# A change to a kernel

A Trainium2 kernel in raw Bass. Each change is traced through the code before it is run; then its result is given, and at the end why.

## The kernel

This version passes the check below. Parts that the changes do not touch are left out, as marked.

~~~python
from contextlib import ExitStack
import concourse.bass as bass
from concourse import mybir
P = 128
F32 = mybir.dt.float32
BF16 = mybir.dt.bfloat16
ALU = mybir.AluOpType
ACT = mybir.ActivationFunctionType
AX = mybir.AxisListType
LN_EPS = 1e-5
RMS_EPS = 1e-6
QUANT_EPS = 1e-6
N_HEADS = 4
EXP_LN = "natural_log_exp_and_others"
# ... lines 15 to 21 stand in the diff
    STATE = d["m0_Alog"].shape[2]
    HALVES = d["m0_Alog"].shape[0]
    FFN_H = d["gateT"].shape[1]
    FB = (FFN_H + P - 1) // P
    FFN_ROWS = [min(P, FFN_H - P * j) for j in range(FB)]
    MH = d["fcT"].shape[1] // P
    E = d["w1"].shape[0]
    MOE_H = d["w2"].shape[1]
    MB = MOE_H // P
    QB = T // P
# ... lines 32 to 37 stand in the diff
        def sb(name, shape, dt=F32):
            return ctx.enter_context(nc.sbuf_tensor(name, shape, dt))
        bank = ctx.enter_context(nc.psum_tensor("bank", [P, 8, T], F32))
        sems = {}
# ... lines 42 to 47 left out
        ident = sb("ident", [P, P])
        center = sb("center", [P, P])
        mean_d = sb("mean_d", [P, P])
        mean_h = sb("mean_h", [P, P])
# ... lines 52 to 59 stand in the diff
        one_col = sb("one_col", [P, 1])
        M = []
        for m in range(2):
            M.append(dict(
# ... lines 64 to 75 left out
        wgate = sb("wgate", [P, FFN_H])
        wup = sb("wup", [P, FFN_H])
        wdown = sb("wdown", [P, FB, D])
        fc = sb("fc", [P, MH * P])
        proj = sb("proj", [P, MH, D])
        lnw = sb("lnw", [P, MH])
        lnb = sb("lnb", [P, MH])
# ... lines 83 to 89 stand in the diff
        xl = sb("xl", [P, T])
        xn = [sb(f"xn{m}", [P, PAD + T]) for m in range(2)]
        rstd_m = sb("rstd_m", [P, T])
        xs = sb("xs", [P, HALVES, T])
# ... lines 94 to 98 left out
        delta = sb("delta", [P, HALVES, T])
        du = sb("du", [P, HALVES, T])
        yd = du
        dbu = sb("dbu", [P, 2, HALVES, T])
        hst = sb("hst", [P, 2, HALVES, T])
        sp_abs, sp_max = hst[:, 0], hst[:, 1]
        hc = sb("hc", [P, 4, HALVES, T])
        csb = sb("csb", [P, 2, T])
        winx = [hst[:, 0, 0, 0:HALVES * P], hst[:, 1, 0, 0:HALVES * P]]
        xkeep = sb("xkeep", [P, T])
        h0 = sb("h0", [P, T])
        nrm = sb("nrm", [P, T])
# ... lines 111 to 119 left out
        gs = sb("gs", [P, 4, T])
        gc = sb("gc", [P, 4, T])
        prob, probT = gs, gc
        x1 = sb("x1", [P, T])
# ... lines 124 to 142 stand in the diff
        MBANK, DBANK = 0, 6
        GROUPS, n = [], 0
        while n < STATE:
            size = 2 if n % PAIR_EVERY == 0 and n + 1 < STATE else 1
            GROUPS.append(tuple(range(n, n + size)))
            n += size
        GROUP_OF = [g for g, group in enumerate(GROUPS) for _ in group]
        PAIRS_UP_TO = [sum(len(x) == 2 for x in GROUPS[:g + 1]) for g in range(len(GROUPS))]
# ... lines 151 to 157 stand in the diff
                ("conv", 2), ("z", 2), ("xs", 2), ("zs", 2), ("proj", 1), ("dtrows", 1),
                ("hi", 1), ("rest", 1), ("mid", 1), ("midcopy", 1), ("lo", 1), ("dtp", 2),
                ("spabs", 2), ("spmax", 2), ("spexp", 1), ("spln", 1), ("delta", 1), ("du", 1),
# ... lines 161 to 166 left out
                ("attT", 1), ("o_mm", 1), ("h1", 1),
                ("gate_mm", FB), ("up_mm", FB), ("gs", FB), ("gu", FB), ("down_mm", 1),
# ... lines 169 to 182 stand in the diff
        def seq(t, k):
            return t[:, k, :] if isinstance(k, int) else t[:, bass.ds(k, 1), :].rearrange("p o t -> p (o t)")
        early, late = [], []
        early += [(dst[:], d[key]) for dst, key in ((center, "center"), (mean_d, "mean_d"), (norm_m, "norm_m"))]
        for m in range(2):
# ... lines 188 to 193 left out
            early.append((M[m]["wdt"][:], d[f"m{m}_dtT"]))
            early.append((M[m]["db"][:], d[f"m{m}_db"]))
            early.append((M[m]["A"][:], d[f"m{m}_Alog"].rearrange("h p n -> p h n")))
            early.append((M[m]["dskip"][:], d[f"m{m}_D"]))
# ... lines 198 to 210 stand in the diff
        @block.sync
        def _(sp):
            def load_x(k):
                sp.dma_start(xin[:], d["xT"][bass.ds(k, 1), :, :].rearrange("o p t -> (o p) t")) \
                    .then_inc(sems["x_loaded"], 16)
            load_x(0)
            for dst, src in early:
# ... lines 218 to 231 stand in the diff
                if step == 3:
                    pool.wait_ge(sems["ffn_res"], nth(k, "ffn_res"))
                    pool.tensor_tensor(x1[:], nrm[:], xkeep[:], ALU.add).then_inc(sems["x1"], 1)
            def mamba(c, side):
                for step in range(HEAD):
                    side(step)
                for n in range(STATE):
# ... lines 239 to 243 left out
                    pool.tensor_tensor(hc[:, n % 4], hst[:, n % 2],
                                       csb[:, n % 2:n % 2 + 1, :].to_broadcast([P, HALVES, T]),
                                       ALU.mult).then_inc(sems["hc"], 1)
                    if len(GROUPS[GROUP_OF[n]]) == 2 and GROUPS[GROUP_OF[n]][1] == n:
                        pool.wait_ge(sems["hc"], nth(c, "hc", n + 1))
                        pool.tensor_tensor(hc[:, (n - 1) % 4], hc[:, (n - 1) % 4], hc[:, n % 4], ALU.add) \
                            .then_inc(sems["pair"], 1)
            mamba(0, lambda step: None)
            with pool.Fori(1, SEQS) as k:
                mamba(2 * k - 1, lambda step: ff_side(k - 1, step))
# ... lines 254 to 259 stand in the diff
            act.wait_ge(sems["early_loaded"], 16 * len(early))
            for m in range(2):
                act.activation(M[m]["A"][:], M[m]["A"][:], ACT.Exp).then_inc(sems["setup_act"], 1)
            act.wait_ge(sems["setup_dve"], 1)
            def inverse_root(norm, i, var_bank, eps, tile):
                act.wait_ge(sems[norm + "_var"], nth(i, norm + "_var"))
                act.activation(tile[:], bank[:, var_bank, :], ACT.Ln, bias=eps[:]).then_inc(sems[norm + "_logged"], 1)
                act.wait_ge(sems[norm + "_logged"], nth(i, norm + "_logged"))
                act.activation(tile[:], tile[:], ACT.Exp, scale=-0.5).then_inc(sems[norm + "_rstd"], 1)
            def head_norm(c, m, k):
                act.wait_ge(sems["ln_centered"], nth(c, "ln_centered"))
                act.activation(rstd_m[:], bank[:, 0, :], ACT.Square).then_inc(sems["ln_squared"], 1)
                inverse_root("ln", c, 1, eps_ln, rstd_m)
                if m == 0:
                    act.wait_ge(sems["ln_done"], nth(c, "ln_done"))
                    act.activation(rstd_m[:], xl[:], ACT.Square).then_inc(sems["rms_squared"], 1)
                    inverse_root("rms", k, 1, eps_rms, rstd_m)
            def head_silu(c, m, follows):
                for h in range(HALVES):
# ... lines 279 to 281 left out
                    act.activation(xs[:, h], bank[:, 2 + h, :], ACT.Silu, bias=M[m]["cb"][:, h:h + 1]) \
                        .then_inc(sems["xs"], 1)
# ... lines 284 to 289 left out
            def mamba(c, m, side, follower=None):
# ... lines 291 to 313 left out
                act.wait_ge(sems["delta"], nth(c, "delta"))
                act.wait_ge(sems["spmax"], nth(c, "spmax", 2))
                for n in range(STATE):
                    for h in range(HALVES):
                        if n >= 1:
                            act.wait_ge(sems["scan"], nth(c, "scan", 2 * n - 1 + h))
                        act.activation(bank[:, 2 + h, :], delta[:, h], ACT.Exp,
                                       scale=w["A"][:, h, n:n + 1]).then_inc(sems["dA"], 1)
                    act.wait_ge(sems["cbc"], nth(c, "cbc", n + 1))
                    if n >= 2:
                        act.wait_ge(sems["hc"], nth(c, "hc", n - 1))
# ... lines 325 to 329 left out
            def attention_side(k, step):
                if step == 0:
                    act.wait_ge(sems["res"], nth(side_res(k), "res"))
                    act.activation(rstd_d[:], h0[:], ACT.Square).then_inc(sems["dn_squared"], 1)
                    act.activation(xkeep[:], xin[:], ACT.Copy).then_inc(sems["xkeep"], 1)
# ... lines 335 to 343 left out
                if 0 <= i < TILES:
# ... lines 345 to 349 left out
                    act.activation(prob[:, i % 2, 0:keys], bank[:, DBANK + i % 2, 0:keys], ACT.Exp,
                                   bias=nmax[:, i:i + 1], accum_out=psums[:, j, h:h + 1]) \
# ... lines 352 to 369 left out
            def ff_side(k, step):
# ... lines 371 to 378 left out
                            .then_inc(sems["gs"], 1)
# ... lines 380 to 385 left out
                if step == 8:
                    for j in range(MH):
                        act.wait_ge(sems["fc_mm"], nth(k, "fc_mm", j + 1))
                        act.activation(gs[:, j], bank[:, DBANK + j % 2, :], ACT.Gelu).then_inc(sems["gelu"], 1)
                    act.preload_act_table_set(EXP_LN)
                if step == 12:
                    act.wait_ge(sems["gcen"], nth(k, "gcen"))
                    act.activation(gs[:], gc[:], ACT.Square).then_inc(sems["dn_squared"], 1)
# ... lines 394 to 410 left out
            slot_pair(SEQS - 1, True)
            for step in range(SIDE_STEPS):
                ff_side(SEQS - 1, step)
# ... lines 414 to 439 stand in the diff
            dve.memset(eps_rms[:], RMS_EPS)
            dve.memset(ones[:], 1.0)
# ... lines 442 to 445 left out
            for m in range(2):
# ... lines 447 to 449 left out
                dve.tensor_tensor(w["cw"][:], w["cw"][:], winx[m].unsqueeze(1).to_broadcast([P, TAPS, HALVES * P]),
                                  ALU.mult).then_inc(sems["folded"], 1)
            def ternary_weights():
                dve.wait_ge(sems["late_loaded"], 16 * len(late))
                last = [1]
                def step_done(ins):
                    ins.then_inc(sems["setup_dve"], 1)
                    last[0] += 1
                    dve.wait_ge(sems["setup_dve"], last[0])
# ... lines 459 to 475 left out
                dve.wait_ge(sems["ln_rstd"], nth(c, "ln_rstd"))
                dve.tensor_tensor(xl[:] if m == 0 else xn[1][:, PAD:], bank[:, 0, :], rstd_m[:], ALU.mult) \
                    .then_inc(sems["ln_done"], 1)
# ... lines 479 to 483 left out
            def mamba(c, m, k, side, follower=None):
# ... lines 485 to 503 left out
                dve.tensor_tensor(delta[:], sp_max, sp_abs, ALU.add).then_inc(sems["delta"], 1)
                dve.wait_ge(sems["delta"], nth(c, "delta"))
                dve.tensor_tensor(du[:], delta[:], xs[:], ALU.mult).then_inc(sems["du"], 1)
                side(4)
                side(5)
                dve.wait_ge(sems["du"], nth(c, "du"))
# ... lines 510 to 522 left out
                        dve.wait_ge(sems["hc"], nth(c, "hc", n - 1))
# ... lines 524 to 539 left out
                dst, res = (h0[:], xl[:]) if m == 0 else (seq(x3, k), x2[:])
                dve.tensor_tensor(dst, bank[:, 1, :], res, ALU.add).then_inc(sems["res"], 1)
# ... lines 542 to 565 left out
            def ff_side(k, step):
# ... lines 567 to 572 left out
                        dve.wait_ge(sems["gs"], nth(k, "gs", j + 1))
# ... lines 574 to 582 left out
                if step == 11:
                    dve.wait_ge(sems["gmean"], nth(k, "gmean"))
                    dve.tensor_tensor(gc[:], gs[:], bank[:, DBANK:DBANK + 1, :].to_broadcast([P, MH, T]),
                                      ALU.subtract).then_inc(sems["gcen"], 1)
                if step == 15:
                    dve.wait_ge(sems["pj_mm"], nth(k, "pj_mm"))
                    dve.wait_ge(sems["dn_rstd"], nth(4 * k + 3, "dn_rstd"))
                    dve.tensor_tensor(h1[:], bank[:, DBANK, :], rstd_d[:], ALU.mult).then_inc(sems["pj_scaled"], 1)
# ... lines 591 to 605 left out
            with dve.Fori(1, SEQS - 1) as k:
                slot_pair(k, False)
            slot_pair(SEQS - 1, True)
            for step in range(SIDE_STEPS):
# ... lines 610 to 656 stand in the diff
                return pe.matmul(dst, lhsT, rhs, start=start, stop=stop)
            def ternary_weights():
                pe.wait_ge(sems["setup_dve"], 3)
                pe.wait_ge(sems["res"], 1)
                mm(bank[:, 0, 0:2], ones[:], absr[:]).then_inc(sems["setup_pe"], 1)
                pe.wait_ge(sems["setup_dve"], SETUP_DONE[0] - 1)
                for j in range(MH):
                    last = mm(bank[:, 0, 2:3], proj[:, j, :], lnb[:, j:j + 1], j == 0, j == MH - 1)
                last.then_inc(sems["setup_pe"], 1)
                pe.wait_ge(sems["setup_dve"], SETUP_DONE[0])
            def variance(norm, i, dst_bank, tile):
                pe.wait_ge(sems[norm + "_squared"], nth(i, norm + "_squared"))
                mm(bank[:, dst_bank, :], mean_d[:], tile[:]).then_inc(sems[norm + "_var"], 1)
            def head_norm(c, m, k):
                if m == 0:
                    pe.wait_ge(sems["x_loaded"], nth(k, "x_loaded", 16))
                else:
                    pe.wait_ge(sems["x2"], nth(k, "x2"))
                mm(bank[:, 0, :], center[:], (xin if m == 0 else x2)[:]).then_inc(sems["ln_centered"], 1)
                variance("ln", c, 1, rstd_m)
            def head_conv(c, m, k, follows):
# ... lines 678 to 681 left out
                    pe.wait_ge(sems["ln_done"], nth(c, "ln_done"))
                for h in range(HALVES):
                    for tap in range(TAPS):
                        last = mm(bank[:, 2 + h, :], M[m]["cw"][:, tap, P * h:P * h + P], xn[m][:, tap:tap + T],
# ... lines 686 to 691 left out
            def mamba(c, m, k, side, late_side, follower=None):
# ... lines 693 to 698 left out
                for h in range(HALVES):
                    pe.wait_ge(sems["xs"], nth(c, "xs", h + 1))
                    last = mm(bank[0:rows, 0, :], w["wx"][:, h, :], xs[:, h], h == 0, h == HALVES - 1)
# ... lines 702 to 721 left out
                def accumulate(g):
                    first = GROUPS[g][0]
                    if len(GROUPS[g]) == 2:
                        pe.wait_ge(sems["pair"], nth(c, "pair", PAIRS_UP_TO[g]))
                    else:
                        pe.wait_ge(sems["hc"], nth(c, "hc", first + 1))
                    for h in range(HALVES):
                        last = mm(bank[:, 4 + h, :], ident[:], hc[:, first % 4, h], g == 0, g == len(GROUPS) - 1)
# ... lines 730 to 774 left out
            def attention_late(k, step):
# ... lines 776 to 794 left out
                if step == SIDE_STEPS - 1:
                    pe.wait_ge(sems["att"], nth(k, "att"))
                    for j in range(QB):
                        last = pe.transpose(bank[:, DBANK, P * j:P * j + P], att[:, j, :], ident[:])
# ... lines 799 to 801 left out
            def ff_side(k, step):
# ... lines 803 to 808 left out
                            pe.wait_ge(sems["gs"], nth(k, "gs", j - 1))
# ... lines 810 to 814 left out
                            pe.wait_ge(sems["gs"], nth(k, "gs", j + 2))
# ... lines 816 to 819 left out
                if step == 3:
                    for j, rows in enumerate(FFN_ROWS):
                        pe.wait_ge(sems["gu"], nth(k, "gu", max(j + 1, 2)))
                        last = mm(bank[:, DBANK, :], wdown[0:rows, j, :], gc[0:rows, j], j == 0, j == FB - 1)
# ... lines 824 to 837 left out
                if step == 10:
                    pe.wait_ge(sems["gelu"], nth(k, "gelu", MH))
                    for j in range(MH):
                        last = mm(bank[:, DBANK, :], mean_h[:], gs[:, j], j == 0, j == MH - 1)
                    last.then_inc(sems["gmean"], 1)
                if step == 13:
                    pe.wait_ge(sems["dn_squared"], nth(4 * k + 3, "dn_squared"))
                    for j in range(MH):
                        last = mm(bank[:, DBANK + 1, :], mean_h[:], gs[:, j], j == 0, j == MH - 1)
                    last.then_inc(sems["dn_var"], 1)
                if step == 14:
                    for j in range(MH):
                        last = mm(bank[:, DBANK, :], projw[:, j, :], gc[:, j], j == 0, j == MH - 1)
                    last.then_inc(sems["pj_mm"], 1)
# ... lines 852 to 870 left out
            for step in range(SIDE_STEPS):
                ff_side(SEQS - 1, step)
            pe.wait_ge(sems["res"], nth(2 * SEQS - 2, "res"))
            head_norm(2 * SEQS - 1, 1, SEQS - 1)
# ... lines 875 to 914 stand in the diff
    from concourse import mybir
    from concourse.bass_utils import run_bass_kernel_spmd
    a = {k: np.asarray(v) for k, v in a.items()}
    x = a["L0_attn_x"]
    SEQS, T, D = x.shape
    f32 = np.float32
    half_cols = lambda v: v.reshape(2, 128).T
    STATE, E, QB, BCR = 16, 8, T // 128, 32
    xp = a["L0_attn_x_proj_w"]
    eye = np.eye(128, dtype=f32)
    pick = np.zeros((3 * BCR, BCR, 128), f32)
# ... lines 926 to 934 stand in the diff
    put = {
        "xT": x.transpose(0, 2, 1),
# ... lines 937 to 944 stand in the diff
        "m0_cb": half_cols(a["L0_attn_conv_b"]), "m0_wx": xp.T, "m0_dtT": a["L0_attn_dt_w"].T,
        "m0_db": half_cols(a["L0_attn_dt_b"]), "m0_Alog": a["L0_attn_A_log"].reshape(2, 128, STATE),
# ... lines 947 to 959 left out
    for name in ("pick", "ident16", "causal"):
        put[name] = put[name].astype(ml_dtypes.bfloat16)
    nc = bacc.Bacc("TRN2", target_bir_lowering=False, num_devices=1)
    arrays, dram = {}, {}
    for name, v in put.items():
# ... lines 965 to 971 stand in the diff
~~~

## The check

Each version is built for the chip and then run in the instruction-level simulator with its race detector on. The run must end, and the outputs must be finite and agree with the reference within bounds. A version can fail by a data race, a semaphore race, a deadlock, NaN or inf, wrong values, a read of memory that it has not written, or a refusal by the build. The simulator fills memory that was never written with NaN and refuses most reads of bytes that still belong to an earlier tile.

## Change 1, to the kernel above

~~~diff
--- before.py
+++ after.py
@@ -15,7 +15,7 @@
 PAIR_EVERY = 3
 PER = {}
 SETUP_DONE = []
-def build(nc, d, out):
+def build(nc, d, sorted_rows, out):
     SEQS, D, T = d["xT"].shape
     TAPS = d["m0_cw"].shape[0]
     PAD = TAPS - 1
@@ -32,6 +32,10 @@
     HD = D // N_HEADS
     SCALE = float(HD) ** -0.5
     BCR = 2 * STATE
+    G = SEQS * QB
+    NT = d["blank"].shape[0] // P
+    ROW = d["blank"].shape[1]
+    MEAN, RSTD, PROB, TOKEN = D, D + 1, D + 2, D + 3
     DTR = {0: 1, 1: d["m1_dtT"].shape[0]}
     assert D == P and T == 512 and HALVES == 2
     with ExitStack() as ctx:
@@ -52,8 +56,12 @@
         ones = sb("ones", [P, P])
         causal = sb("causal", [P, P], BF16)
         pick = sb("pick", [3 * BCR, BCR, P], BF16)
-        eminus = sb("eminus", [P, QB, E])
-        rowpick = sb("rowpick", [E, E, P])
+        eminus = sb("eminus", [P, E])
+        token_id = sb("token_id", [P, G])
+        earlier = sb("earlier", [P, P])
+        new_expert = sb("new_expert", [P, E, G])
+        tile_starts = sb("tile_starts", [P, G])
+        tile_id = sb("tile_id", [P, NT])
         ident16 = sb("ident16", [P, P], BF16)
         eps_ln = sb("eps_ln", [P, 1])
         eps_rms = sb("eps_rms", [P, 1])
@@ -83,7 +91,7 @@
         projw = sb("projw", [P, MH, D])
         projb = sb("projb", [P, 1])
         router = sb("router", [P, E])
-        router_b = sb("router_b", [1, E])
+        router_b = sb("router_b", [P, E])
         w1 = sb("w1", [P, E, 2 * MOE_H])
         w2 = sb("w2", [P, E, MB, D])
         xin = sb("xin", [P, T])
@@ -124,19 +132,34 @@
         att = x1[:].rearrange("p (j n) -> p j n", j=QB)
         x2 = sb("x2", [P, T])
         x3 = sb("x3", [P, SEQS, T])
-        n3 = nrm
-        lg = sb("lg", [P, QB, E])
-        lmax = sb("lmax", [P, QB])
-        le = sb("le", [P, QB, E])
-        lsum = sb("lsum", [P, QB])
-        lprob = sb("lprob", [P, QB])
-        eqm = sb("eqm", [P, QB, E])
-        cand = sb("cand", [P, QB, E])
-        first = sb("first", [P, QB])
-        onehot = sb("onehot", [P, QB, E])
-        gate = sb("gate", [P, QB, E])
-        gateT = sb("gateT", [E, T])
-        gbc, es, eg, ey = hst[:, 0], hst[:, 1], delta, du
+        router_c = sb("router_c", [P, E])
+        stats = sb("stats", [P, G, 6])
+        meanvar = sb("meanvar", [P, G, 2])
+        lg = sb("lg", [P, G, E])
+        lmax = sb("lmax", [P, G])
+        le = sb("le", [P, G, E])
+        lsum = sb("lsum", [P, G])
+        cand = sb("cand", [P, G, E])
+        first = sb("first", [P, G])
+        onehot = sb("onehot", [P, E, G])
+        upto = sb("upto", [P, E, G])
+        place = sb("place", [P, E, G])
+        starts = sb("starts", [P, E, G])
+        tiles_of = sb("tiles_of", [P, E])
+        tiles_upto = sb("tiles_upto", [P, E])
+        tiles_before = sb("tiles_before", [P, E])
+        row_f = sb("row_f", [P, G])
+        row_of = sb("row_of", [P, G], mybir.dt.uint32)
+        past = sb("past", [P, NT, E])
+        expert_f = sb("expert_f", [P, NT])
+        expert_of = sb("expert_of", [P, NT], mybir.dt.int32)
+        target = sb("target", [P, 2], mybir.dt.uint32)
+        trows = hc[:].rearrange("p a h t -> p (a h t)")[:, 0:G * ROW].rearrange("p (g w) -> p g w", w=ROW)
+        srows = hc[:].rearrange("p a h t -> p (a h t)")[:, 0:NT * ROW].rearrange("p (g w) -> p g w", w=ROW)
+        nrow = gs[:, 0, 0:2 * D].rearrange("p (s n) -> p s n", s=2)
+        xT = gs[:, 1, 0:2 * P].rearrange("p (s n) -> p s n", s=2)
+        orow = gs[:, 2, 0:2 * D].rearrange("p (s n) -> p s n", s=2)
+        es, ey, eyT = delta, du, xs
         absr = sb("absr", [P, 2])
         thr = sb("thr", [P, 4])
         qtmp, qtmp2 = x1, x2
@@ -151,7 +174,7 @@
         TILES = N_HEADS * QB
         for name, per in (
                 ("early_loaded", 0), ("late_loaded", 0), ("folded", 0), ("setup_dve", 0), ("setup_act", 0), ("setup_pe", 0),
-                ("x_loaded", 16), ("out_stored", 16), ("xkeep", 1), ("outs_ready", 1),
+                ("x_loaded", 16), ("even_stored", 16), ("odd_stored", 16), ("xkeep", 1),
                 ("ln_centered", 1), ("ln_squared", 1), ("ln_var", 1), ("ln_logged", 1), ("ln_rstd", 1), ("ln_done", 1),
                 ("rms_squared", 1), ("rms_var", 1), ("rms_logged", 1), ("rms_rstd", 1), ("rms_done", 1),
                 ("dn_squared", 1), ("dn_var", 1), ("dn_logged", 1), ("dn_rstd", 1), ("dn_done", 1), ("dn_centered", 1),
@@ -169,14 +192,19 @@
                 ("ffn_res", 1), ("x1", 1),
                 ("fc_mm", MH), ("gelu", MH), ("gmean", 1), ("gcen", 1), ("pj_mm", 1), ("pj_scaled", 1),
                 ("x2", 1),
-                ("logit_mm", 1), ("lmax", 1), ("lsub", 1), ("lexp", 1), ("lsum", 1), ("lprob", 1),
-                ("eqm", 1), ("cand", 1), ("first", 1), ("onehot", 1), ("gate", 1), ("gateT_mm", 1),
-                ("gateT", 1), ("gbc_mm", E), ("gbc", E), ("ea_mm", E * MB), ("eg_mm", E * MB),
-                ("es", E * MB), ("eg", E * MB), ("ey", E * MB), ("ew2", E * MB)):
+("router_mm", 1), ("router_c", 1), ("xrow_mm", SEQS), ("xrow", SEQS), ("logit_mm", 1), ("stats", G),
+                ("meanvar", G), ("mlog", 1), ("rstd", 1), ("lscaled", 1), ("lbiased", 1), ("lmax", 1), ("lsub", 1),
+                ("lexp", 1), ("lsum", 1), ("eqm", 1), ("cand", 1), ("first", 1), ("onehot", 1), ("count_mm", 1),
+                ("route", 0), ("rows_made", 0), ("row_of", 1), ("experts", 1), ("scattered", 16), ("blanked", 16),
+                ("srows_first", 16), ("srows_rest", 16),
+                ("nrow", 1), ("xT_mm", 1), ("xT", 1), ("ea_mm", 1), ("eg_mm", 1), ("es", 1), ("ey", 1),
+                ("eyT_mm", 1), ("eyT", 1), ("down_e", 1), ("target", 1), ("orow", 1)):
             PER[name] = per
             sems[name] = ctx.enter_context(nc.semaphore(name))
         def nth(i, name, k=1):
             return i * PER[name] + k
+        STORED = ("even_stored", "odd_stored")
+        FIRST_TILES = 4
         HEAD = 6
         SIDE_STEPS = HEAD + STATE
         TILE0 = 3
@@ -198,13 +226,15 @@
             early.append((M[m]["wo"][:], d[f"m{m}_wo"].rearrange("(h p) n -> p h n", p=P)))
         early += [(pick[:], d["pick"]), (ident[:], d["ident"])]
         late += [(dst[:], d[key]) for dst, key in (
-            (mean_h, "mean_h"), (causal, "causal"), (ident16, "ident16"), (eminus, "eminus"), (rowpick, "rowpick"),
+            (mean_h, "mean_h"), (causal, "causal"), (ident16, "ident16"), (eminus, "eminus"), (token_id, "token_id"),
+            (earlier, "earlier"), (new_expert, "new_expert"), (tile_starts, "tile_starts"), (tile_id, "tile_id"),
             (norm_a, "norm_a"), (norm_f, "norm_f"), (wq, "qT"), (wk, "kT"), (wv, "vT"), (wo, "oT"),
-            (wgate, "gateT"), (wup, "upT"), (fc, "fcT"), (router, "router"), (router_b, "router_b"),
+            (wgate, "gateT"), (wup, "upT"), (fc, "fcT"), (router, "router"),
             (lnw, "lnw"), (lnb, "lnb"))]
         for j, rows in enumerate(FFN_ROWS):
             late.append((wdown[0:rows, j, :], d["downT"][P * j:P * j + rows, :]))
         late.append((proj[:], d["projT"].rearrange("(j p) n -> p j n", p=P)))
+        late.append((router_b[:], d["router_b"].to_broadcast([P, E])))
         late.append((w1[:], d["w1"].rearrange("e p n -> p e n")))
         late.append((w2[:], d["w2"].rearrange("e (j p) n -> p e j n", p=P)))
         block = ctx.enter_context(nc.Block())
@@ -218,14 +248,14 @@
                 sp.dma_start(dst, src).then_inc(sems["early_loaded"], 16)
             for dst, src in late:
                 sp.dma_start(dst, src).then_inc(sems["late_loaded"], 16)
+            sp.dma_start(sorted_rows, d["blank"]).then_inc(sems["blanked"], 16)
             with sp.Fori(1, SEQS) as k:
                 sp.wait_ge(sems["xkeep"], nth(k - 1, "xkeep"))
                 load_x(k)
-            with sp.Fori(0, SEQS) as b:
-                sp.wait_ge(sems["outs_ready"], nth(b, "outs_ready"))
-                sp.dma_start(out[bass.ds(b, 1), :, :].rearrange("o p t -> (o p) t"), seq(x3, b)) \
-                    .then_inc(sems["out_stored"], 16)
-            sp.wait_ge(sems["out_stored"], 16 * SEQS)
+            sp.wait_ge(sems["scattered"], nth(0, "scattered", 16 * G))
+            by_tile = sorted_rows.rearrange("(i p) w -> p i w", p=P)
+            sp.dma_start(srows[:, 0:FIRST_TILES, :], by_tile[:, 0:FIRST_TILES, :]).then_inc(sems["srows_first"], 16)
+            sp.dma_start(srows[:, FIRST_TILES:, :], by_tile[:, FIRST_TILES:, :]).then_inc(sems["srows_rest"], 16)
         @block.gpsimd
         def _(pool):
             def ff_side(k, step):
@@ -254,6 +284,18 @@
                 mamba(2 * k, lambda step: None)
             ff_side(SEQS - 1, 3)
             mamba(2 * SEQS - 1, lambda step: None)
+            pool.wait_ge(sems["blanked"], 16)
+            pool.wait_ge(sems["rows_made"], 5)
+            pool.wait_ge(sems["row_of"], 1)
+            for g in range(G):
+                pool.indirect_dma_start(sorted_rows, bass.IndirectOffsetOnAxis(row_of[:, g:g + 1], 0),
+                                        trows[:, g, :], None).then_inc(sems["scattered"], 16)
+            for i in range(NT):
+                pool.wait_ge(sems["orow"], nth(i, "orow"))
+                pool.indirect_dma_start(out, bass.IndirectOffsetOnAxis(target[:, i % 2:i % 2 + 1], 0),
+                                        orow[:, i % 2, :], None).then_inc(sems[STORED[i % 2]], 16)
+            pool.wait_ge(sems["even_stored"], 16 * NT // 2)
+            pool.wait_ge(sems["odd_stored"], 16 * NT // 2)
         @block.scalar
         def _(act):
             act.preload_act_table_set(EXP_LN)
@@ -414,26 +456,50 @@
             head_norm(2 * SEQS - 1, 1, SEQS - 1)
             head_silu(2 * SEQS - 1, 1, True)
             mamba(2 * SEQS - 1, 1, lambda step: None)
-            with act.Fori(0, SEQS) as b:
-                act.preload_act_table_set(EXP_LN)
-                act.wait_ge(sems["ln_centered"], nth(b + 2 * SEQS, "ln_centered"))
-                act.activation(rstd_m[:], bank[:, 0, :], ACT.Square).then_inc(sems["ln_squared"], 1)
-                inverse_root("ln", b + 2 * SEQS, 1, eps_ln, rstd_m)
-                act.wait_ge(sems["lsub"], nth(b, "lsub"))
-                act.activation(le[:], lg[:], ACT.Exp).then_inc(sems["lexp"], 1)
-                act.wait_ge(sems["gateT_mm"], nth(b, "gateT_mm"))
-                act.activation(gateT[:], bank[0:E, 0, :], ACT.Copy).then_inc(sems["gateT"], 1)
-                for e in range(E):
-                    act.wait_ge(sems["gbc_mm"], nth(b, "gbc_mm", e + 1))
-                    if e >= 2:
-                        act.wait_ge(sems["ey"], nth(b, "ey", MB * (e - 1)))
-                    act.activation(gbc[:, e % 2], bank[:, 0, :], ACT.Copy).then_inc(sems["gbc"], 1)
-                    for j in range(MB):
-                        i = e * MB + j
-                        act.wait_ge(sems["ea_mm"], nth(b, "ea_mm", i + 1))
-                        if i >= 2:
-                            act.wait_ge(sems["eg"], nth(b, "eg", i - 1))
-                        act.activation(es[:, i % 2], bank[:, 2 + i % 2, :], ACT.Silu).then_inc(sems["es"], 1)
+            act.preload_act_table_set(EXP_LN)
+            act.wait_ge(sems["router_mm"], 1)
+            act.activation(router_c[:], bank[:, 4, 0:E], ACT.Copy).then_inc(sems["router_c"], 1)
+            act.wait_ge(sems["res"], nth(2 * SEQS - 1, "res"))
+            for b in range(SEQS):
+                act.wait_ge(sems["xrow_mm"], nth(0, "xrow_mm", b + 1))
+                act.activation(trows[:, QB * b:QB * b + QB, 0:D], bank[:, b, :].rearrange("p (j n) -> p j n", n=D),
+                               ACT.Copy).then_inc(sems["xrow"], 1)
+            act.wait_ge(sems["meanvar"], nth(0, "meanvar", G))
+            act.activation(trows[:, :, RSTD], meanvar[:, :, 1], ACT.Ln, bias=eps_ln[:]).then_inc(sems["mlog"], 1)
+            act.wait_ge(sems["mlog"], 1)
+            act.activation(trows[:, :, RSTD], trows[:, :, RSTD], ACT.Exp, scale=-0.5).then_inc(sems["rstd"], 1)
+            act.wait_ge(sems["lsub"], 1)
+            act.activation(le[:], lg[:], ACT.Exp).then_inc(sems["lexp"], 1)
+            def turned(i, s):
+                act.wait_ge(sems["xT_mm"], nth(i, "xT_mm"))
+                act.activation(xT[:, s], bank[:, 0, 0:P], ACT.Copy).then_inc(sems["xT"], 1)
+            def silu_of(i, s, reused):
+                act.wait_ge(sems["ea_mm"], nth(i, "ea_mm"))
+                if reused:
+                    act.wait_ge(sems["ey"], nth(i - 2, "ey"))
+                act.activation(es[:, s], bank[:, 1 + s, :], ACT.Silu).then_inc(sems["es"], 1)
+            def hidden_turned(i, s, reused):
+                act.wait_ge(sems["eyT_mm"], nth(i, "eyT_mm"))
+                if reused:
+                    act.wait_ge(sems["down_e"], nth(i - 2, "down_e"))
+                act.activation(eyT[:, s], bank[:, 5, :], ACT.Copy).then_inc(sems["eyT"], 1)
+            turned(0, 0)
+            for i in range(2):
+                silu_of(i, i, False)
+                turned(i + 1, 1 - i)
+                if i >= 1:
+                    hidden_turned(0, 0, False)
+            with act.Fori(1, NT // 2 - 1) as pair:
+                for s in range(2):
+                    silu_of(2 * pair + s, s, True)
+                    turned(2 * pair + s + 1, 1 - s)
+                    hidden_turned(2 * pair + s - 1, 1 - s, True)
+            for i in range(NT - 2, NT + 1):
+                if i < NT:
+                    silu_of(i, i % 2, True)
+                if i + 1 < NT:
+                    turned(i + 1, (i + 1) % 2)
+                hidden_turned(i - 1, (i - 1) % 2, True)
         @block.vector
         def _(dve):
             dve.memset(eps_ln[:], LN_EPS)
@@ -610,47 +676,114 @@
                 ff_side(SEQS - 1, step)
             head_ln(2 * SEQS - 1, 1)
             mamba(2 * SEQS - 1, 1, SEQS - 1, lambda step: None)
-            with dve.Fori(0, SEQS) as b:
-                dve.wait_ge(sems["ln_rstd"], nth(b + 2 * SEQS, "ln_rstd"))
-                dve.tensor_tensor(n3[:], bank[:, 0, :], rstd_m[:], ALU.mult).then_inc(sems["ln_done"], 1)
-                dve.wait_ge(sems["logit_mm"], nth(b, "logit_mm"))
-                logits = bank[:, 2, 0:QB * E].rearrange("p (j e) -> p j e", e=E)
-                dve.tensor_reduce(lmax[:], logits, AX.X, ALU.max).then_inc(sems["lmax"], 1)
-                dve.wait_ge(sems["lmax"], nth(b, "lmax"))
-                dve.tensor_tensor(lg[:], logits, lmax[:].unsqueeze(2).to_broadcast([P, QB, E]),
-                                  ALU.subtract).then_inc(sems["lsub"], 1)
-                dve.wait_ge(sems["lsub"], nth(b, "lsub"))
-                dve.tensor_scalar(eqm[:], lg[:], 0.0, None, ALU.is_ge).then_inc(sems["eqm"], 1)
-                dve.wait_ge(sems["eqm"], nth(b, "eqm"))
-                dve.tensor_tensor(cand[:], eqm[:], eminus[:], ALU.mult).then_inc(sems["cand"], 1)
-                dve.wait_ge(sems["cand"], nth(b, "cand"))
-                dve.tensor_reduce(first[:], cand[:], AX.X, ALU.min).then_inc(sems["first"], 1)
-                dve.wait_ge(sems["first"], nth(b, "first"))
-                dve.tensor_tensor(onehot[:], eminus[:], first[:].unsqueeze(2).to_broadcast([P, QB, E]),
-                                  ALU.is_equal).then_inc(sems["onehot"], 1)
-                dve.wait_ge(sems["lexp"], nth(b, "lexp"))
-                dve.tensor_reduce(lsum[:], le[:], AX.X, ALU.add).then_inc(sems["lsum"], 1)
-                dve.wait_ge(sems["lsum"], nth(b, "lsum"))
-                dve.reciprocal(lprob[:], lsum[:]).then_inc(sems["lprob"], 1)
-                dve.wait_ge(sems["lprob"], nth(b, "lprob"))
-                dve.wait_ge(sems["onehot"], nth(b, "onehot"))
-                dve.tensor_tensor(gate[:], onehot[:], lprob[:].unsqueeze(2).to_broadcast([P, QB, E]),
-                                  ALU.mult).then_inc(sems["gate"], 1)
-                for e in range(E):
-                    for j in range(MB):
-                        i = e * MB + j
-                        dve.wait_ge(sems["es"], nth(b, "es", i + 1))
-                        dve.wait_ge(sems["eg_mm"], nth(b, "eg_mm", i + 1))
-                        dve.tensor_tensor(eg[:, i % 2], es[:, i % 2], bank[:, 4 + i % 2, :], ALU.mult) \
-                            .then_inc(sems["eg"], 1)
-                        dve.wait_ge(sems["eg"], nth(b, "eg", i + 1))
-                        dve.wait_ge(sems["gbc"], nth(b, "gbc", e + 1))
-                        if i >= 2:
-                            dve.wait_ge(sems["ew2"], nth(b, "ew2", i - 1))
-                        dve.tensor_tensor(ey[:, i % 2], eg[:, i % 2], gbc[:, e % 2], ALU.mult) \
-                            .then_inc(sems["ey"], 1)
-                dve.wait_ge(sems["ew2"], nth(b, "ew2", E * MB))
-                dve.tensor_tensor(seq(x3, b), bank[:, 6, :], seq(x3, b), ALU.add).then_inc(sems["outs_ready"], 1)
+            for g in range(G):
+                if g % QB == 0:
+                    dve.wait_ge(sems["xrow"], nth(0, "xrow", g // QB + 1))
+                dve.bn_stats(stats[:, g, :], trows[:, g, 0:D]).then_inc(sems["stats"], 1)
+            for g in range(G):
+                dve.wait_ge(sems["stats"], nth(0, "stats", g + 1))
+                dve.bn_aggr(meanvar[:, g, :], stats[:, g, :]).then_inc(sems["meanvar"], 1)
+            dve.tensor_copy(trows[:, :, TOKEN], token_id[:]).then_inc(sems["rows_made"], 1)
+            dve.wait_ge(sems["meanvar"], nth(0, "meanvar", G))
+            dve.tensor_copy(trows[:, :, MEAN], meanvar[:, :, 0]).then_inc(sems["rows_made"], 1)
+            dve.wait_ge(sems["logit_mm"], 1)
+            dve.wait_ge(sems["rstd"], 1)
+            logits = bank[:, 4, 0:G * E].rearrange("p (g e) -> p g e", e=E)
+            dve.tensor_tensor(lg[:], logits, trows[:, :, RSTD:RSTD + 1].to_broadcast([P, G, E]), ALU.mult) \
+                .then_inc(sems["lscaled"], 1)
+            dve.wait_ge(sems["lscaled"], 1)
+            dve.tensor_tensor(lg[:], lg[:], router_b[:].unsqueeze(1).to_broadcast([P, G, E]), ALU.add) \
+                .then_inc(sems["lbiased"], 1)
+            dve.wait_ge(sems["lbiased"], 1)
+            dve.tensor_reduce(lmax[:], lg[:], AX.X, ALU.max).then_inc(sems["lmax"], 1)
+            dve.wait_ge(sems["lmax"], 1)
+            dve.tensor_tensor(lg[:], lg[:], lmax[:].unsqueeze(2).to_broadcast([P, G, E]),
+                              ALU.subtract).then_inc(sems["lsub"], 1)
+            dve.wait_ge(sems["lsub"], 1)
+            dve.scalar_tensor_tensor(cand[:], lg[:], 0.0, eminus[:].unsqueeze(1).to_broadcast([P, G, E]),
+                                     ALU.is_ge, ALU.mult).then_inc(sems["cand"], 1)
+            dve.wait_ge(sems["cand"], 1)
+            dve.tensor_reduce(first[:], cand[:], AX.X, ALU.min).then_inc(sems["first"], 1)
+            dve.wait_ge(sems["first"], 1)
+            dve.tensor_tensor(onehot[:], eminus[:].unsqueeze(2).to_broadcast([P, E, G]),
+                              first[:].unsqueeze(1).to_broadcast([P, E, G]), ALU.is_equal).then_inc(sems["onehot"], 1)
+            dve.wait_ge(sems["lexp"], 1)
+            dve.tensor_reduce(lsum[:], le[:], AX.X, ALU.add).then_inc(sems["lsum"], 1)
+            dve.wait_ge(sems["lsum"], 1)
+            dve.reciprocal(trows[:, :, PROB], lsum[:]).then_inc(sems["rows_made"], 1)
+            step = [0]
+            def routed(ins):
+                ins.then_inc(sems["route"], 1)
+                step[0] += 1
+                dve.wait_ge(sems["route"], step[0])
+            flat = lambda t: t[:].rearrange("p e g -> p (e g)")
+            ranks = bank[:, 5, 0:E * G].rearrange("p (e g) -> p e g", g=G)
+            totals = bank[:, 6, 0:E * G].rearrange("p (e g) -> p e g", g=G)
+            dve.wait_ge(sems["count_mm"], 1)
+            routed(dve.tensor_tensor_scan(flat(upto), flat(new_expert), bank[:, 6, 0:E * G], 0.0, ALU.mult, ALU.add))
+            dve.tensor_tensor(place[:], upto[:], totals, ALU.subtract).then_inc(sems["rows_made"], 1)
+            routed(dve.tensor_tensor(starts[:], upto[:, :, G - 1:G].to_broadcast([P, E, G]),
+                                     tile_starts[:].unsqueeze(1).to_broadcast([P, E, G]), ALU.is_gt))
+            dve.wait_ge(sems["rows_made"], 4)
+            dve.tensor_tensor(place[:], place[:], ranks, ALU.add).then_inc(sems["rows_made"], 1)
+            routed(dve.tensor_reduce(tiles_of[:], starts[:], AX.X, ALU.add))
+            routed(dve.tensor_tensor_scan(tiles_upto[:], ones[:, 0:E], tiles_of[:], 0.0, ALU.mult, ALU.add))
+            dve.tensor_tensor(past[:], tiles_upto[:].unsqueeze(1).to_broadcast([P, NT, E]),
+                              tile_id[:].unsqueeze(2).to_broadcast([P, NT, E]), ALU.is_le).then_inc(sems["route"], 1)
+            routed(dve.tensor_tensor(tiles_before[:], tiles_upto[:], tiles_of[:], ALU.subtract))
+            step[0] += 1
+            dve.wait_ge(sems["route"], step[0])
+            dve.wait_ge(sems["rows_made"], 5)
+            routed(dve.scalar_tensor_tensor(place[:], tiles_before[:].unsqueeze(2).to_broadcast([P, E, G]), float(P),
+                                            place[:], ALU.mult, ALU.add))
+            routed(dve.tensor_tensor(place[:], place[:], onehot[:], ALU.mult))
+            routed(dve.tensor_reduce(row_f[:], place[:].rearrange("p e g -> p g e"), AX.X, ALU.add))
+            dve.tensor_copy(row_of[:], row_f[:]).then_inc(sems["row_of"], 1)
+            routed(dve.tensor_reduce(expert_f[:], past[:], AX.X, ALU.add))
+            dve.tensor_scalar(expert_of[:], expert_f[:], float(E - 1), None, ALU.min).then_inc(sems["experts"], 1)
+            def normalized(i, s, reused, index):
+                if reused:
+                    dve.wait_ge(sems["xT_mm"], nth(i - 2, "xT_mm"))
+                dve.tensor_scalar(nrow[:, s], index(0, D), index(MEAN, MEAN + 1), index(RSTD, RSTD + 1),
+                                  ALU.subtract, ALU.mult).then_inc(sems["nrow"], 1)
+            def gated(i, s, reused):
+                dve.wait_ge(sems["es"], nth(i, "es"))
+                dve.wait_ge(sems["eg_mm"], nth(i, "eg_mm"))
+                if reused:
+                    dve.wait_ge(sems["eyT_mm"], nth(i - 2, "eyT_mm"))
+                dve.tensor_tensor(ey[:, s], es[:, s], bank[:, 3 + s, :], ALU.mult).then_inc(sems["ey"], 1)
+            def finished(i, s, pair, index):
+                if not (isinstance(pair, int) and pair == 0):
+                    dve.wait_ge(sems[STORED[s]], nth(pair - 1, STORED[s], 16))
+                dve.tensor_scalar(target[:, s:s + 1], index(TOKEN, TOKEN + 1), 0.0, None, ALU.add) \
+                    .then_inc(sems["target"], 1)
+                dve.wait_ge(sems["down_e"], nth(i, "down_e"))
+                dve.scalar_tensor_tensor(orow[:, s], bank[:, 6 + s, 0:D], index(PROB, PROB + 1), index(0, D),
+                                         ALU.mult, ALU.add).then_inc(sems["orow"], 1)
+            def of_tile(i):
+                if isinstance(i, int):
+                    return lambda a, b: srows[:, i, a:b]
+                return lambda a, b: srows[:, bass.ds(i, 1), a:b].rearrange("p o w -> p (o w)")
+            dve.wait_ge(sems["srows_first"], 16)
+            for i in range(2):
+                normalized(i, i, False, of_tile(i))
+            for i in range(2):
+                gated(i, i, False)
+                normalized(i + 2, i, True, of_tile(i + 2))
+            dve.wait_ge(sems["srows_rest"], 16)
+            for i in range(2, 4):
+                gated(i, i - 2, True)
+                normalized(i + 2, i - 2, True, of_tile(i + 2))
+                finished(i - 2, i - 2, 0, of_tile(i - 2))
+            with dve.Fori(2, NT // 2 - 1) as pair:
+                for s in range(2):
+                    gated(2 * pair + s, s, True)
+                    normalized(2 * pair + s + 2, s, True, of_tile(2 * pair + s + 2))
+                    finished(2 * pair + s - 2, s, pair - 1, of_tile(2 * pair + s - 2))
+            for i in range(NT - 2, NT + 2):
+                if i < NT:
+                    gated(i, i % 2, True)
+                finished(i - 2, i % 2, (i - 2) // 2, of_tile(i - 2))
         @block.tensor
         def _(pe):
             def mm(dst, lhsT, rhs, start=True, stop=True):
@@ -875,40 +1008,75 @@
             head_conv(2 * SEQS - 1, 1, SEQS - 1, True)
             mamba(2 * SEQS - 1, 1, SEQS - 1, nothing, nothing)
             pe.wait_ge(sems["res"], nth(2 * SEQS - 1, "res"))
-            with pe.Fori(0, SEQS) as b:
-                mm(bank[:, 0, :], center[:], seq(x3, b)).then_inc(sems["ln_centered"], 1)
-                variance("ln", b + 2 * SEQS, 1, rstd_m)
-                pe.wait_ge(sems["ln_done"], nth(b + 2 * SEQS, "ln_done"))
+            mm(bank[:, 4, 0:E], center[:], router[:]).then_inc(sems["router_mm"], 1)
+            for b in range(SEQS):
                 for j in range(QB):
-                    mm(bank[:, 2, E * j:E * j + E], n3[:, P * j:P * j + P], router[:], True, False)
-                    last = mm(bank[:, 2, E * j:E * j + E], ones[0:1, :], router_b[:], False, True)
-                last.then_inc(sems["logit_mm"], 1)
-                pe.wait_ge(sems["gate"], nth(b, "gate"))
-                for j in range(QB):
-                    last = pe.transpose(bank[0:E, 0, P * j:P * j + P], gate[:, j, :], ident[:])
-                last.then_inc(sems["gateT_mm"], 1)
-                pe.wait_ge(sems["gateT"], nth(b, "gateT"))
-                def down(i):
-                    pe.wait_ge(sems["ey"], nth(b, "ey", i + 1))
-                    mm(bank[:, 6, :], w2[:, i // MB, i % MB, :], ey[:, i % 2], i == 0, i == E * MB - 1) \
-                        .then_inc(sems["ew2"], 1)
-                for e in range(E):
-                    if e >= 1:
-                        pe.wait_ge(sems["gbc"], nth(b, "gbc", e))
-                    mm(bank[:, 0, :], rowpick[:, e, :], gateT[:]).then_inc(sems["gbc_mm"], 1)
-                    for j in range(MB):
-                        i = e * MB + j
-                        if i >= 2:
-                            pe.wait_ge(sems["eg"], nth(b, "eg", i - 1))
-                        mm(bank[:, 2 + i % 2, :], w1[:, e, P * j:P * j + P], n3[:]) \
-                            .then_inc(sems["ea_mm"], 1)
-                        mm(bank[:, 4 + i % 2, :], w1[:, e, MOE_H + P * j:MOE_H + P * j + P], n3[:]) \
-                            .then_inc(sems["eg_mm"], 1)
-                        if i >= 2:
-                            down(i - 2)
-                down(E * MB - 2)
-                down(E * MB - 1)
-                pe.wait_ge(sems["outs_ready"], nth(b, "outs_ready"))
+                    last = pe.transpose(bank[:, b, P * j:P * j + P], x3[:, b, P * j:P * j + P], ident[:])
+                last.then_inc(sems["xrow_mm"], 1)
+            pe.wait_ge(sems["router_c"], 1)
+            for g in range(G):
+                last = mm(bank[:, 4, E * g:E * g + E], x3[:, g // QB, P * (g % QB):P * (g % QB) + P], router_c[:])
+            last.then_inc(sems["logit_mm"], 1)
+            pe.wait_ge(sems["onehot"], 1)
+            mm(bank[:, 5, 0:E * G], earlier[:], onehot[:].rearrange("p e g -> p (e g)"))
+            mm(bank[:, 6, 0:E * G], ones[:], onehot[:].rearrange("p e g -> p (e g)")).then_inc(sems["count_mm"], 1)
+            def turn(i, s):
+                pe.wait_ge(sems["nrow"], nth(i, "nrow"))
+                pe.transpose(bank[:, 0, 0:P], nrow[:, s], ident[:]).then_inc(sems["xT_mm"], 1)
+            def expert(i):
+                return nc.values_load(expert_of[0:1, i:i + 1] if isinstance(i, int) else expert_of[0:1, bass.ds(i, 1)],
+                                      engines=[mybir.EngineType.PE], min_val=0, max_val=E - 1,
+                                      skip_runtime_bounds_check_because="clamped to the last expert on the chip")
+            def up(i, s, reused):
+                e = expert(i)
+                of_expert = w1[:, bass.ds(e, 1), :].rearrange("p o n -> p (o n)")
+                pe.wait_ge(sems["xT"], nth(i, "xT"))
+                if reused:
+                    pe.wait_ge(sems["es"], nth(i - 2, "es"))
+                mm(bank[:, 1 + s, :], xT[:, s], of_expert[:, 0:MOE_H]).then_inc(sems["ea_mm"], 1)
+                if reused:
+                    pe.wait_ge(sems["ey"], nth(i - 2, "ey"))
+                mm(bank[:, 3 + s, :], xT[:, s], of_expert[:, MOE_H:]).then_inc(sems["eg_mm"], 1)
+            def turn_hidden(i, s):
+                pe.wait_ge(sems["ey"], nth(i, "ey"))
+                if not (isinstance(i, int) and i == 0):
+                    pe.wait_ge(sems["eyT"], nth(i - 1, "eyT"))
+                for j in range(MB):
+                    last = pe.transpose(bank[:, 5, P * j:P * j + P], ey[:, s, P * j:P * j + P], ident[:])
+                last.then_inc(sems["eyT_mm"], 1)
+            def down(i, s, reused):
+                e = expert(i)
+                of_expert = w2[:, bass.ds(e, 1), :, :].rearrange("p o j n -> p (o j) n")
+                pe.wait_ge(sems["eyT"], nth(i, "eyT"))
+                if reused:
+                    pe.wait_ge(sems["orow"], nth(i - 2, "orow"))
+                for j in range(MB):
+                    last = mm(bank[:, 6 + s, 0:D], eyT[:, s, P * j:P * j + P], of_expert[:, j, :], j == 0, j == MB - 1)
+                last.then_inc(sems["down_e"], 1)
+            pe.wait_ge(sems["experts"], 1)
+            turn(0, 0)
+            for i in range(4):
+                up(i, i % 2, i >= 2)
+                turn(i + 1, 1 - i % 2)
+                if i >= 1:
+                    turn_hidden(i - 1, 1 - i % 2)
+                if i >= 2:
+                    down(i - 2, i % 2, False)
+            with pe.Fori(2, NT // 2 - 1) as pair:
+                for s in range(2):
+                    i = 2 * pair + s
+                    up(i, s, True)
+                    turn(i + 1, 1 - s)
+                    turn_hidden(i - 1, 1 - s)
+                    down(i - 2, s, True)
+            for i in range(NT - 2, NT + 2):
+                if i < NT:
+                    up(i, i % 2, True)
+                if i + 1 < NT:
+                    turn(i + 1, (i + 1) % 2)
+                if i - 1 < NT:
+                    turn_hidden(i - 1, (i - 1) % 2)
+                down(i - 2, i % 2, True)
 def kernel(**a):
     import numpy as np
     import concourse.bacc as bacc
@@ -926,9 +1094,11 @@
     for part in range(3):
         for n in range(BCR):
             pick[part * BCR + n, n, :] = 1
-    rowpick = np.zeros((E, E, 128), f32)
-    for e in range(E):
-        rowpick[e, e, :] = 1
+    TOKENS = SEQS * T
+    G = TOKENS // 128
+    NT = G + E + (G + E) % 2
+    blank = np.zeros((NT * 128, D + 4), f32)
+    blank[:, -1] = TOKENS + np.arange(NT * 128)
     heads = np.repeat(np.arange(2), 2)
     def per_head(w):
         return w.reshape(2, 32, D)[heads].reshape(128, D).T
@@ -937,8 +1107,13 @@
         "ident": eye, "ident16": eye, "center": eye - f32(1 / 128), "mean_d": np.full((128, 128), 1 / 128, f32),
         "mean_h": np.full((128, 128), 1 / 512, f32),
         "causal": np.triu(np.full((128, 128), -1e30, f32), 1),
-        "pick": pick, "rowpick": rowpick,
-        "eminus": np.broadcast_to(np.arange(E, dtype=f32) - E, (128, QB, E)),
+        "pick": pick, "blank": blank,
+        "eminus": np.broadcast_to(np.arange(E, dtype=f32) - E, (128, E)),
+        "token_id": np.arange(TOKENS, dtype=f32).reshape(G, 128).T,
+        "earlier": np.triu(np.ones((128, 128), f32), 1),
+        "new_expert": np.broadcast_to((np.arange(G) > 0).astype(f32), (128, E, G)),
+        "tile_starts": np.broadcast_to(128 * np.arange(G, dtype=f32), (128, G)),
+        "tile_id": np.broadcast_to(np.arange(NT, dtype=f32), (128, NT)),
         "norm_m": a["L0_attn_norm_m_w"][:, None], "norm_a": a["L0_attn_norm_attn_w"][:, None],
         "norm_f": a["L0_attn_norm_ffn_w"][:, None],
         "m0_win": a["L0_attn_in_proj_w"].T, "m0_cw": a["L0_attn_conv_w"][:, 0, :].T,
@@ -965,7 +1140,8 @@
         v = np.ascontiguousarray(v)
         arrays["in_" + name] = v
         dram[name] = nc.dram_tensor("in_" + name, v.shape, mybir.dt.from_np(v.dtype), kind="ExternalInput").ap()
-    out = nc.dram_tensor("out_xT", (SEQS, D, T), mybir.dt.float32, kind="ExternalOutput").ap()
-    build(nc, dram, out)
+    out = nc.dram_tensor("out_rows", (TOKENS + NT * 128, D), mybir.dt.float32, kind="ExternalOutput").ap()
+    sorted_rows = nc.dram_tensor("sorted_rows", (NT * 128, D + 4), mybir.dt.float32).ap()
+    build(nc, dram, sorted_rows, out)
     r = run_bass_kernel_spmd(nc, [arrays], core_ids=[0])
-    return r.results[0]["out_xT"].transpose(0, 2, 1)
+    return r.results[0]["out_rows"][0:TOKENS].reshape(SEQS, T, D)
~~~

### Trace

1. Hunks in order.
- `build` gains `sorted_rows`; new constants G, NT, ROW and columns MEAN, RSTD, PROB, TOKEN.
- Constants: `rowpick` goes; `token_id`, `earlier`, `new_expert`, `tile_starts`, `tile_id` come; `router_b` becomes [P, E].
- Scratch: routing tiles; `trows` and `srows` over `hc`; `nrow`, `xT`, `orow` in `gs`; `es, ey, eyT = delta, du, xs`.
- Semaphores: the gate set is replaced by routing, scatter and expert sets.
- sync: `blanked` DMA, two `srows` loads; the output loop goes.
- gpsimd: G row scatters, NT output scatters.
- scalar, vector, tensor: per-sequence dense MoE replaced by sort and per-tile pipeline on banks 0 to 7.
- host: new arrays, `out_rows`, internal `sorted_rows`.

2. Shapes. P = D = 128, T = 512, so QB = 4. SEQS is not printed; `bank[:, b, :]` next to bank 4 fits SEQS ≤ 4. With SEQS = 4: G = 16, NT = 24, ROW = 132. `srows` takes 24·132 = 3168 of `hc`'s 4096 floats. Up-projection into `bank[:, 1 + s, :]` needs MOE_H = 512, MB = 4, which fits the [P, 2, 512] buffers and the four transposes into bank 5. Space: removed `rowpick` 4096 B and `gateT` 2048 B offset additions of about 6 KiB, so no sum is needed.

3. Can the aliases be overwritten too early? ACT writes `trows` after `res` reaches its last value. That follows the PE accumulation over `hc` and thus Pool's writes. PE also waits that `res` before touching banks 0 to 3. The `srows` DMA waits `scattered` ≥ 256, all sixteen completions, so no partial count passes. DVE's reads of `trows` precede `row_of`, which Pool awaits before the scatters. Closed.

4. Are all row columns written before scattering? `rows_made`: TOKEN 1, MEAN 2, PROB 3, `place` subtract 4, add 5. DVE passed `xrow` = SEQS and `rstd` before PROB. Pool waits `rows_made` 5, `row_of` 1 and `blanked` 16. Closed.

5. Does the router math hold? `center` is symmetric, so `router_c` is the centred router; logits are x·router_c, times rstd, plus bias. `router_c` is copied from bank 4 before PE rewrites bank 4 (`pe.wait_ge(sems["router_c"], 1)`). Sixteen `start=True` matmuls share bank 4 on disjoint columns, and nothing accumulates; the Trainium skill's PSUM page says only bits, not data, are cleared. The top probability is 1/lsum since the maximum was subtracted. `first`, the minimum over `cand`, takes the smallest index among maxima. Closed.

6. Routing. `earlier` is strict upper, so ranks[m] counts partitions k < m. The scan multiplies by 0 at g = 0 and 1 otherwise, so it restarts per expert; upto − totals is the exclusive count. Example: expert count 300 gives starts true for 0, 128, 256, so 3 tiles. `past` counts experts with tiles_upto ≤ i; the result is clamped to 7. At most 16 + 7 tiles are used, below 24. Each PSUM instruction has one PSUM tensor input. `route`: 1 scan, 2 starts, 3 tiles_of, 4 tiles_upto, 5 past, 6 tiles_before. The inner wait is 5, then `step[0] += 1` waits 6. All increments come from the same in-order queue. `rows_made` 5 is awaited before `place` is updated. Closed.

7. Expert pipeline, hazards.
- Bank 0: turn(i+1) follows up(i), which waits xT(i), so ACT has read turn(i).
- xT slot: turned(i+1) follows silu_of(i), which waits ea_mm(i); the matmuls of up(i−1) come earlier, and matmuls complete in order by the Trainium skill's TensorE page.
- Banks 1, 2: es(i−2). Banks 3, 4: ey(i−2). Bank 5: eyT(i−1). Banks 6, 7: orow(i−2).
- nrow: xT_mm(i−2). es: ey(i−2). ey: eyT_mm(i−2). eyT: down_e(i−2).
- First use of banks 3 to 6: ACT read xrow banks before turned(0); DVE read logits, ranks and totals before `experts`, which PE waits on.
Each reuse has a wait.

8. Loop ranges, NT = 24.
- PE: up 0..3, loop pair 2..10 gives 4..21, tail 22, 23; th 0..23; down 0..23.
- ACT: silu 0, 1, then 2..21, then 22, 23; turned 0..23; hidden 0, then 1..20, then 21..23. At pair = 1, s = 0, hidden 1 waits down_e nth(−1) = 0, met at once, and slot 1 has no prior use.
- DVE: gated 0..3, 4..21, 22, 23; normalized 0..5, then 6..23; finished 0, 1, 2..19, 20..23.
Counts agree. `normalized` touches tile 4 only after `srows_rest`.

9. Can the waits form a cycle? At PE trip i: turn(i+1) needs normalized(i+1), which DVE issues in its trip i−1 after gated(i−1), needing es and eg of i−1, from PE trip i−1. DVE's previous finished(i−4) needs down(i−4), PE trip i−2. th(i−1) needs eyT(i−2), from ACT trip i−1, needing eyT_mm(i−2) and down_e(i−4), both earlier on PE. finished(i−3) needs down from PE trip i−1. Every dependency points to an earlier trip or earlier line; no cycle.

10. Output scatters. finished with pair ≥ 1 waits STORED[s] ≥ 16·pair, the previous store of that slot, before rewriting `target` and `orow`; thus one DMA is in flight per semaphore. Does `orow` cover `target`, whose own semaphore nobody awaits? `target` precedes `orow` on DVE; the Trainium skill calls DVE's queue strict FIFO and says the next op does not start until the pipe empties, the exception being consumers overlapping the tail. `orow`'s increment comes at its own completion, later. Closed, with slight reliance on the checker's model. Final waits 16·24//2 = 192 equal twelve stores each.

11. Do scattered rows collide? Token rows are unique by expert offset and rank; filler rows carry TOKENS + row, at most 2048 + 3071 = 5119, inside 5120 rows. All are below 2^24. Fillers have RSTD 0 and x 0, giving zero. `sorted_rows` is fully blanked before reads. Unwritten rows of `out_rows` above TOKENS are sliced away on the host. A detector treating an indirect destination as the whole tensor would object to concurrent scatters; no printed line settles that, while the actual bytes are disjoint.

12. Operands. `target` and `row_of` are uint32 indices from fp32 integers. GpSimd issues only DMA on SBUF and DRAM. fp32 moving operands are at most 512 wide, one bank. `values_load` follows `experts`. Dynamic `srows` pointer scalars inside `Fori` stay [P, 1] at 4-byte alignment; the Trainium skill does not say whether a register offset is refused there. `late` counts scale with `len(late)`, and DVE's `ternary_weights` waits them before any new constant is used; PE follows through `setup_dve`.

13. Weighing: no certain fault was found. The riskiest new access is the `srows` load over `trows`, closed by `sp.wait_ge(sems["scattered"], nth(0, "scattered", 16 * G))`. The residue is the treatment of concurrent indirect scatters and the register-offset operands. The forecast is that it passes.

Verdict before the run: it passes the check (chance of passing: 71 in 100).

### Result

The version passed the check.

## Why change 1 passed

A near version failed with a semaphore race:

~~~text
SemaphoreRace: DVE (I-6571) waits for semaphore $107 out_stored >= 16, which can be met by Pool (I-652) (incremented it to 16) and also by Pool (I-656) (incremented it to 32): on hardware the wait may pass after either.
~~~

From that version to this one:

~~~diff
--- before.py
+++ after.py
@@ -175,5 +175,5 @@
         for name, per in (
                 ("early_loaded", 0), ("late_loaded", 0), ("folded", 0), ("setup_dve", 0), ("setup_act", 0), ("setup_pe", 0),
-                ("x_loaded", 16), ("out_stored", 16), ("xkeep", 1),
+                ("x_loaded", 16), ("even_stored", 16), ("odd_stored", 16), ("xkeep", 1),
                 ("ln_centered", 1), ("ln_squared", 1), ("ln_var", 1), ("ln_logged", 1), ("ln_rstd", 1), ("ln_done", 1),
                 ("rms_squared", 1), ("rms_var", 1), ("rms_logged", 1), ("rms_rstd", 1), ("rms_done", 1),
@@ -204,4 +204,5 @@
         def nth(i, name, k=1):
             return i * PER[name] + k
+        STORED = ("even_stored", "odd_stored")
         FIRST_TILES = 4
         HEAD = 6
@@ -293,6 +294,7 @@
                 pool.wait_ge(sems["orow"], nth(i, "orow"))
                 pool.indirect_dma_start(out, bass.IndirectOffsetOnAxis(target[:, i % 2:i % 2 + 1], 0),
-                                        orow[:, i % 2, :], None).then_inc(sems["out_stored"], 16)
-            pool.wait_ge(sems["out_stored"], 16 * NT)
+                                        orow[:, i % 2, :], None).then_inc(sems[STORED[i % 2]], 16)
+            pool.wait_ge(sems["even_stored"], 16 * NT // 2)
+            pool.wait_ge(sems["odd_stored"], 16 * NT // 2)
         @block.scalar
         def _(act):
@@ -751,7 +753,7 @@
                     dve.wait_ge(sems["eyT_mm"], nth(i - 2, "eyT_mm"))
                 dve.tensor_tensor(ey[:, s], es[:, s], bank[:, 3 + s, :], ALU.mult).then_inc(sems["ey"], 1)
-            def finished(i, s, reused, index):
-                if reused:
-                    dve.wait_ge(sems["out_stored"], nth(i - 2, "out_stored", 16))
+            def finished(i, s, pair, index):
+                if not (isinstance(pair, int) and pair == 0):
+                    dve.wait_ge(sems[STORED[s]], nth(pair - 1, STORED[s], 16))
                 dve.tensor_scalar(target[:, s:s + 1], index(TOKEN, TOKEN + 1), 0.0, None, ALU.add) \
                     .then_inc(sems["target"], 1)
@@ -773,14 +775,14 @@
                 gated(i, i - 2, True)
                 normalized(i + 2, i - 2, True, of_tile(i + 2))
-                finished(i - 2, i - 2, False, of_tile(i - 2))
+                finished(i - 2, i - 2, 0, of_tile(i - 2))
             with dve.Fori(2, NT // 2 - 1) as pair:
                 for s in range(2):
                     gated(2 * pair + s, s, True)
                     normalized(2 * pair + s + 2, s, True, of_tile(2 * pair + s + 2))
-                    finished(2 * pair + s - 2, s, True, of_tile(2 * pair + s - 2))
+                    finished(2 * pair + s - 2, s, pair - 1, of_tile(2 * pair + s - 2))
             for i in range(NT - 2, NT + 2):
                 if i < NT:
                     gated(i, i % 2, True)
-                finished(i - 2, i % 2, True, of_tile(i - 2))
+                finished(i - 2, i % 2, (i - 2) // 2, of_tile(i - 2))
         @block.tensor
         def _(pe):
~~~

The easiest place to break is reuse of the two slots of `orow` and `target` while output scatters are in flight. Pool issues the store of tile i on `sems[STORED[i % 2]]`. Before refilling slot s, `finished` runs `dve.wait_ge(sems[STORED[s]], nth(pair - 1, STORED[s], 16))`, that is 16·pair. The next store of the same parity is held by `pool.wait_ge(sems["orow"], nth(i, "orow"))`, and that `orow` follows the wait. So each semaphore has at most one store in flight, and 16·pair can only mean that the earlier store of that slot landed.

The near version counted both slots on `out_stored`. DVE waited for 16 before refilling slot 0 while the store of slot 1 could also be in flight. The message says so: I-652 raised it to 16, I-656 to 32, and the wait may pass after either; likely these are the stores of tiles 0 and 1. The rule comes from the message and from the Trainium skill's DMA page: two DMAs in flight sharing a semaphore can fill the count before the first has landed. What a chip run does with the near version: not run.

The sixteen row scatters share `scattered`, but only the full 16·G is waited for.

The trace in hindsight. Step 10 decided it: it computed 16·pair and found "one DMA is in flight per semaphore". Recounted, 16·24//2 = 192, twelve stores each, holds. Its "the next op does not start until the pipe empties" is too strong: the Trainium skill adds that a next op that is not held starts earlier. No gap follows here, as Pool waits on `orow`, raised by a later instruction on DVE's FIFO queue.

The other counts recomputed hold: tiles at most 23, highest row 5119, `route` 6, the trip ranges for NT = 24. SEQS = 4 in step 2 is a guess. Step 3's claim that the last `res` follows the PE accumulation over `hc` rests partly on left-out lines. Step 12's "GpSimd issues only DMA on SBUF and DRAM" holds only for the lines that this change adds; kept lines also run `pool.tensor_tensor` on SBUF, which harms nothing here.

The pass settles, for the checker, step 11's doubt on concurrent scatters and step 12's on register offsets.

To carry over. When output scatters from alternating buffer slots gate the reuse of a slot, check that any later store on the semaphore waited on is ordered after that wait, or after the stores that the wait counts have landed; a DMA semaphore for each slot, as here, is one way.
